# A change to a kernel

A Trainium2 kernel in raw Bass. Each change is traced through the code before it is run; then its result is given, and at the end why.

## The inputs

From the reference program:

~~~python
kernel_name = 'mk_conv_seq_d2_conv_nchw256_r4_4a30dc'
~~~

The reference program's inputs, by name, type and shape:

~~~text
x: float32 [8, 64, 32, 32]
L0_conv_ln1_scale: float32 [64]
L0_conv_ln1_bias: float32 [64]
L0_conv_w_qkv: float32 [64, 192]
L0_conv_b_qkv: float32 [192]
L0_conv_w_proj: float32 [64, 64]
L0_conv_b_proj: float32 [64]
L0_conv_rel_bias_table: float32 [225, 8]
L0_conv_ln2_scale: float32 [64]
L0_conv_ln2_bias: float32 [64]
L0_conv_w_mlp1: float32 [64, 256]
L0_conv_b_mlp1: float32 [256]
L0_conv_w_mlp2: float32 [256, 64]
L0_conv_b_mlp2: float32 [64]
L1_conv_pw1_w: float32 [64, 64]
L1_conv_pw1_b: float32 [64]
L1_conv_fc1_w: float32 [128, 64]
L1_conv_fc1_b: float32 [128]
L1_conv_fc2_w: float32 [64, 128]
L1_conv_fc2_b: float32 [64]
L1_conv_off_w: float32 [6, 64]
L1_conv_off_b: float32 [6]
L1_conv_dw3: float32 [64, 1, 3, 3]
L1_conv_dw5: float32 [64, 1, 5, 5]
L1_conv_dw7: float32 [64, 1, 7, 7]
L1_conv_pw_w: float32 [64, 192]
L1_conv_pw_b: float32 [64]
~~~

## The kernel

This version passes the check below. Parts that the changes do not touch are left out, as marked.

~~~python
import numpy as np
import concourse.bass as bass
from concourse import mybir
from contextlib import ExitStack
B, C, H, W = 8, 64, 32, 32
WS, NH, HD = 8, 8, 8
NB4 = B // 2
PIX = H * W
COLS = NB4 * PIX
G = 512
NG = COLS // G
NW = G // (WS * WS)
T = WS * WS
HIDDEN = 4 * C
KS = C // 2
KERNELS = (3, 5, 7)
TAP = 7
PAD = TAP // 2
PATCH = WS * (2 * WS - 1)
PW = W + 2 * PAD
PIMG = PW * (H + 2 * PAD)
SHIFTS = 128 // KS
NKT = (TAP + 1) // SHIFTS * TAP
SIMG = PW * (PIMG // PW - (SHIFTS - 1))
NTAP = NKT * 2
GATES = ((0, NB4 // 2), (NB4 // 2, NB4 // 2))
EPS1 = 1e-5
SCALE = float(HD) ** -0.5
# ... lines 29 to 41 left out
_CONST = {
# ... lines 43 to 56 left out
_AT, _n = {}, 0
for _k, _v in _CONST.items():
    _AT[_k] = (_n, _n + _v.shape[1])
    _n += _v.shape[1]
NCONST = _n
NFIRST = _AT["average"][1]
_WEIGHTS = {"vec": 16, "proj_w": 128, "mlp2_w": 2 * C, "pw1_w": 128, "fc1_w": 2 * C, "fc2_w": C, "off_w": 6,
            "off_bias": 6, "fc2_bias": C, "fuse_w": 3 * C, "taps": 3 * NTAP}
_RAW = {"qkv": 3 * 128, "proj": 128, "mlp1": 2 * HIDDEN}
def _columns(sizes):
    at, n = {}, 0
    for name, size in sizes.items():
        at[name] = (n, n + size)
        n += size
    return at, n
_WAT, NWEIGHT = _columns(_WEIGHTS)
_RAT, NRAW = _columns(_RAW)
def _constants():
    return np.ascontiguousarray(np.concatenate([np.asarray(v, np.float32) for v in _CONST.values()], axis=1))
def conv_seq_kernel(nc, d, out):
    F32, F32R = mybir.dt.float32, mybir.dt.float32r
    ALU, ACT, AX = mybir.AluOpType, mybir.ActivationFunctionType, mybir.AxisListType
    ctx = ExitStack()
    with ctx:
        attention_memory = ExitStack()
        def sb(name, shape, dt=F32, stack=ctx):
            return stack.enter_context(nc.sbuf_tensor(name, shape, dt))
        def sem(name):
            return ctx.enter_context(nc.semaphore(name))
        consts = sb("consts", [128, NCONST])
        def const(name):
            a, b = _AT[name]
            return consts[:, a:b]
        x = sb("x", [128, COLS])
        x1 = sb("x1", [128, COLS])
        x2 = x
        normed2 = sb("normed2", [128, COLS])
        weights = sb("weights", [128, NWEIGHT])
        def weight(name):
            a, b = _WAT[name]
            return weights[:, a:b]
        vec = weight("vec")
# ... lines 99 to 102 left out
        taps = weight("taps").rearrange("p (m t) -> p m t", t=NTAP)
        fc2_bias, off_bias = weight("fc2_bias")[0:B], weight("off_bias")
        qkv_w = sb("qkv_w", [128, 3, 128])
        mlp1_w = sb("mlp1_w", [128, 2, HIDDEN])
        qkv_bias = sb("qkv_bias", [128, 3])
        q_bias = sb("q_bias", [128, 1])
        proj_bias = sb("proj_bias", [128, 1])
# ... lines 110 to 113 left out
        square, logvar = square_logvar[:, 0, :], square_logvar[:, 1, :]
        square_logvar2 = sb("square_logvar2", [128, 2, G])
        square2, logvar2 = square_logvar2[:, 0, :], square_logvar2[:, 1, :]
# ... lines 117 to 123 left out
        def at(name, shape, dt=F32):
            return sb(name, shape, dt, attention_memory)
        q_heads = at("q_heads", [128, 2, NW, NH, T])
# ... lines 127 to 135 left out
        q, k, normed, rstd = (at(n, [128, G]) for n in ("q", "k", "normed", "rstd"))
        attended, projected, rstd2 = (at(n, [128, G]) for n in ("attended", "projected", "rstd2"))
        inv_sum = at("inv_sum", [128, 4 * T])
        raw = probs[:].rearrange("p w n -> p (w n)")[:, 0:NRAW]
        qkv_raw, proj_raw, mlp1_raw = (raw[:, a:b] for a, b in _RAT.values())
        qkv_raw = qkv_raw.rearrange("p (i o) -> p i o", i=3)
        mlp1_raw = mlp1_raw.rearrange("p (b f) -> p b f", b=2)
        attention_memory.close()
        images = sb("images", [128, 2, NB4, PIMG], F32R)
        shifted = sb("shifted", [128, 2, 2, SIMG], F32R)
        conv_w0 = sb("conv_w0", [128, 2, NKT, 128], F32R)
        before_v = 4 * NW * NH * T + 4 * NW * 128 + 3 * NH * T + 128
        small = sb("small", [128, before_v - 2 * NB4 * PIMG - 4 * SIMG - 2 * NKT * 128])
        hidden = sb("hidden", [128, 2, 4, G])
        conv_w1 = sb("conv_w1", [128, 2, NKT, 128], F32R)
        conv_w = (conv_w0, conv_w1)
        whole_w = sb("whole_w", [128, 2, NKT, 128])
        product5 = sb("product5", [128, 2, 5 * 2, C])
        product3 = sb("product3", [128, 2, 3 * 2, C])
        tap_w = small[:, 0:3 * B * NTAP].rearrange("p (m b t) -> p m b t", m=3, b=B)
        ones = small[:, 3 * B * NTAP:3 * B * NTAP + 128]
        def gate_memory(space, nb):
            n, a0, out = 2 * nb, 0, {}
            for name, shape in (("off_products", (n, 6)), ("greater", (n, C)), ("equal", (n, C)), ("diag", (n, C)),
                                ("score_rep", (SHIFTS, KS)), ("live", (3, n, NTAP)), ("score_row", (C,)), ("offset", (n, 6)),
                                ("gain", (n, 6)), ("shift", (n, 6)), ("pooled", (2, nb)), ("fc1_out", (n,)), ("score_col", (n,)), ("rank", (n,))):
                size = int(np.prod(shape))
                dims = " ".join("abc"[:len(shape)])
                out[name] = space[:, a0:a0 + size].rearrange(f"p ({dims}) -> p {dims}", **dict(zip("abc", shape)))
                a0 += size
            return out
        gates = (gate_memory(whole_w[:, 1].rearrange("p t o -> p (t o)"), GATES[0][1]), gate_memory(x1[:], GATES[1][1]))
        psum = ctx.enter_context(nc.psum_tensor("psum", [128, 8, 512], F32))
        NORM, MISC0, MISC1, MAX0, PROB0, PV = 0, 1, 2, 3, 5, 7
        S = {n: sem(n) for n in (
            "zeroed", "eps_set", "center_in", "consts_in", "x_first", "x_rest", "qkv_in", "raw_in", "weights_in", "rel_in",
            "pe_qkv_bias", "dv_qkv_bias", "qkv_ready", "pe_biases", "weights_ready", "dv_rel_high", "rel_ready",
            "pe_xc", "pe_var", "pe_q", "pe_k", "pe_v", "pe_max", "pe_maxt", "pe_scores", "pe_pv", "pe_proj", "pe_xc2", "pe_var2",
            "ac_sq", "ac_log", "ac_rstd", "ac_q", "ac_k", "ac_v", "ac_probs", "ac_proj", "ac_sq2", "ac_log2", "ac_rstd2",
            "dv_normed", "dv_qb", "dv_kh", "dv_kb", "po_qh", "dv_max", "dv_maxt", "dv_minus", "dv_inv", "dv_att", "dv_x1", "dv_normed2",
# ... lines 176 to 179 left out
        HIDDEN0, MLP, PW1, GATE, CONV0 = 3, 1, (7, 2), 0, 3
        def x_view(g, s):
            base = g * G + s * (G // 2)
            return x[:, bass.ds(base, G // 2)].rearrange("p (a w b) -> p w a b", a=WS, b=WS)
        def stripe(t, s):
            return t[:, s * (G // 2):(s + 1) * (G // 2)].rearrange("p (w a b) -> p w a b", a=WS, b=WS)
# ... lines 186 to 196 left out
            tap = tap.rearrange("p b (h x) -> p (b h) x", h=NKT // TAP)[:, :, 2 * o:2 * (TAP - o)]
            return tap.unsqueeze(3).to_broadcast(shape), fuse_w[:, m, :].unsqueeze(1).unsqueeze(1).to_broadcast(shape)
        GATE_STEPS, GATE_PE, GATE_ACT = 19, 3, 4
        block = ctx.enter_context(nc.Block())
        @block.sync
        def _(sp):
            def load_x(b4, columns, done):
                for bh in range(2):
                    sp.dma_start(x[bh * C:(bh + 1) * C, b4 * PIX + columns.start:b4 * PIX + columns.stop],
                                 d["x"][bh * NB4 + b4, :, columns]).then_inc(done, 16)
            load_x(0, slice(0, G), S["x_first"])
            sp.dma_start(consts[:, NFIRST:], d["consts"][:, NFIRST:]).then_inc(S["consts_in"], 16)
            side = 2 * WS - 1
            run = ((WS - 1) * side + WS) * NH
            for n, name in enumerate(("rel_flipped", "rel_table")):
                src = bass.AP(d[name].tensor, d[name].offset, [[side * NH, WS], [NH, WS], [1, run]])
                sp.dma_start(rel_raw[:, n, :, :].rearrange("p f h -> p (f h)")[:, 0:run], src).then_inc(S["rel_in"], 16)
            load_x(0, slice(G, PIX), S["x_rest"])
            for b4 in range(1, NB4):
                load_x(b4, slice(0, PIX), S["x_rest"])
            def copy_images(b4, bh):
                sp.wait_ge(S["po_images"], NB4 + 2 * b4 + 2)
                for r in range(SHIFTS):
                    src = images[bh * C:bh * C + KS, :, bass.ds(b4, 1), r * PW:r * PW + SIMG].rearrange("p l b f -> p (l b) f")
                    sp.dma_start(shifted[r * KS:(r + 1) * KS, bh, :, :].bitcast(F32), src.bitcast(F32)).then_inc(S[f"shift_in{bh}"], 16)
            def store(b4, bh):
                sp.wait_ge(S["dv_result"], 2 * b4 + bh + 1)
                sp.dma_start(out[bass.ds(bh * NB4 + b4, 1), :, :].rearrange("b c f -> (b c) f"),
                             x2[bh * C:(bh + 1) * C, bass.ds(b4 * PIX, PIX)]).then_inc(S["out_done"], 16)
            copy_images(0, 0)
            copy_images(0, 1)
            with sp.Fori(0, NB4 - 1) as i:
                for bh in range(2):
                    sp.wait_ge(S["pe_conv"], 2 * i + bh + 1)
                    copy_images(i + 1, bh)
                    store(i, bh)
            for bh in range(2):
                store(NB4 - 1, bh)
            sp.wait_ge(S["out_done"], 16 * B)
        @block.gpsimd
        def _(pool):
            pool.memset(q_blocks[:].bitcast(F32), 0.0).then_inc(S["zeroed"], 1)
            for t in (v_blocks[:], k_blocks[:], gaps[:]):
                pool.memset(t, 0.0).then_inc(S["zeroed"], 1)
            pool.memset(ones8[:], 1.0).then_inc(S["zeroed"], 1)
            def q_head(n, par):
                if not (isinstance(n, int) and n < 2):
                    pool.wait_ge(S["pe_scores"], NW * (n - 1))
                pool.wait_ge(S["ac_q"], n + 1)
                shape = [128, NW // 2, NH, T]
                for s in range(2):
                    r = slice(s * NW // 2, (s + 1) * NW // 2)
                    some = q[:].rearrange("p (w t) -> p w t", t=T)[:, r]
                    pool.tensor_tensor(q_heads[:, par, r], some.unsqueeze(2).to_broadcast(shape),
                                       const("head_of_channel").unsqueeze(1).unsqueeze(3).to_broadcast(shape),
                                       ALU.mult).then_inc(S["po_qh"], 1)
            pool.wait_ge(S["consts_in"], 16)
            q_head(0, 0)
            q_head(1, 1)
            with pool.Fori(0, NG // 2 - 1) as i:
                q_head(2 * i + 2, 0)
                q_head(2 * i + 3, 1)
            pool.wait_ge(S["pe_scores"], NW * NG)
            for b4 in range(NB4):
                for part in range(2):
                    ins = pool.memset(images[:, part, b4, :].bitcast(F32), 0.0)
                ins.then_inc(S["po_images"], 1)
            pool.wait_ge(S["pe_pv"], 2 * NG)
            pool.memset(ones, 1.0).then_inc(S["zeroed"], 1)
            def low_image(n, b4, half):
                pool.wait_ge(S["ac_relu"], n + 1)
                pool.tensor_tensor(image_rows(1, n, b4, half), relu_out[:, half, :].rearrange("p (y x) -> p y x", x=W),
                                   image_rows(0, n, b4, half).bitcast(F32), ALU.subtract).then_inc(S["po_images"], 1)
            def products(b4, bh):
                u = 2 * b4 + bh
                if u >= 2:
                    pool.wait_ge(S["low_weights"], u - 1)
                pool.tensor_tensor(taps_window(whole_w[:, bh], 2), *factors(b4, bh, 2), ALU.mult).then_inc(S["po_product"], 1)
                if u > 0:
                    pool.wait_ge(S["dv_whole"], u)
                pool.tensor_tensor(product3[:], *factors(b4, bh, 0), ALU.mult).then_inc(S["po_product"], 1)
# ... lines 278 to 283 left out
                    low_image(2 * b4 + half, b4, half)
            low_image(NG - 4, NB4 - 2, 0)
            pool.wait_ge(S["gate_dve"], GATE_STEPS)
            products(0, 0)
            low_image(NG - 3, NB4 - 2, 1)
            products(0, 1)
            low_image(NG - 2, NB4 - 1, 0)
# ... lines 291 to 300 left out
        NBLOCKS, NZERO = 3, 6
        @block.scalar
        def _(act):
            act.dma_start(consts[:, 0:NFIRST], d["consts"][:, 0:NFIRST]).then_inc(S["center_in"], 16)
            act.dma_start(vec, d["weights"][:, 0:_WAT["vec"][1]]).then_inc(S["qkv_in"], 16)
            nqkv = _RAT["qkv"][1]
            act.dma_start(raw[:, 0:nqkv], d["raw"][:, 0:nqkv]).then_inc(S["qkv_in"], 16)
            act.dma_start(raw[:, nqkv:], d["raw"][:, nqkv:]).then_inc(S["raw_in"], 16)
            act.dma_start(weights[:, _WAT["vec"][1]:], d["weights"][:, _WAT["vec"][1]:]).then_inc(S["weights_in"], 16)
            def square_of_centered(n):
                act.wait_ge(S["pe_xc"], n + 1)
                act.activation(square, psum[:, NORM, :], ACT.Square).then_inc(S["ac_sq"], 1)
            def inverse_deviation(n):
                act.wait_ge(S["pe_var"], n + 1)
                act.activation(logvar, psum[:, MISC0, :], ACT.Ln, bias=eps[:, 0:1]).then_inc(S["ac_log"], 1)
                act.wait_ge(S["ac_log"], n + 1)
                act.activation(rstd[:], logvar, ACT.Exp, scale=-0.5).then_inc(S["ac_rstd"], 1)
            def evacuate_qkv(n, par):
                act.wait_ge(S["pe_q"], n + 1)
                if not (isinstance(n, int) and n == 0):
                    act.wait_ge(S["po_qh"], 2 * n)
                act.activation(q[:], psum[:, MISC0, :], ACT.Identity, bias=q_bias[:, 0:1], scale=SCALE).then_inc(S["ac_q"], 1)
                act.wait_ge(S["pe_k"], n + 1)
                act.activation(k[:], psum[:, MISC1, :], ACT.Identity, bias=qkv_bias[:, 1:2]).then_inc(S["ac_k"], 1)
                act.wait_ge(S["pe_v"], n + 1)
                vb = v_blocks[:, par, :].rearrange("p (w two h e) -> p w two h e", two=2, h=NH, e=32)
                vp = psum[:, MAX0 + 1, :].rearrange("p (w b h e) -> p w b h e", b=2, h=NH, e=HD)
                for odd in range(2):
                    for bh in range(2):
                        act.copy(vb[bh * C:(bh + 1) * C, :, odd, :, bh * HD:(bh + 1) * HD],
                                 vp[odd * T:(odd + 1) * T, :, bh, :, :]).then_inc(S["ac_v"], 1)
            def exponentials(g, w):
                act.wait_ge(S["pe_scores"], NW * g + w + 1)
                act.activation(probs[:, w, :], psum[:, PROB0 + w % 2, :], ACT.Exp).then_inc(S["ac_probs"], 1)
            def evacuate_projection(c):
                act.wait_ge(S["pe_proj"], c + 1)
                act.activation(projected[:], psum[:, MISC1, :], ACT.Identity, bias=proj_bias[:, 0:1]).then_inc(S["ac_proj"], 1)
            def square_of_centered2(c):
                act.wait_ge(S["pe_xc2"], c + 1)
                act.activation(square2, psum[:, NORM, :], ACT.Square).then_inc(S["ac_sq2"], 1)
            def inverse_deviation2(c):
                act.wait_ge(S["pe_var2"], c + 1)
                act.activation(logvar2, psum[:, MISC1, :], ACT.Ln, bias=eps[:, 0:1]).then_inc(S["ac_log2"], 1)
                act.wait_ge(S["ac_log2"], c + 1)
                act.activation(rstd2[:], logvar2, ACT.Exp, scale=-0.5).then_inc(S["ac_rstd2"], 1)
            def step(g, nxt, prev, par):
                if nxt is not None:
                    square_of_centered(nxt)
                exponentials(g, 0)
                exponentials(g, 1)
                if nxt is not None:
                    inverse_deviation(nxt)
                exponentials(g, 2)
                if prev is not None:
                    evacuate_projection(prev)
                exponentials(g, 3)
                if nxt is not None:
                    evacuate_qkv(nxt, 1 - par)
                exponentials(g, 4)
                if prev is not None:
                    square_of_centered2(prev)
                exponentials(g, 5)
                if prev is not None:
                    inverse_deviation2(prev)
                exponentials(g, 6)
                exponentials(g, 7)
            act.add_instruction(mybir.InstLoadActFuncSet(name=nc.get_next_instruction_name(), engine=mybir.EngineType.Activation, act_func_set_id=6))
            square_of_centered(0)
            act.wait_ge(S["eps_set"], 1)
            inverse_deviation(0)
            act.wait_ge(S["qkv_ready"], 1)
            act.wait_ge(S["zeroed"], NBLOCKS)
            evacuate_qkv(0, 0)
            act.wait_ge(S["weights_ready"], 1)
            step(0, 1, None, 0)
            with act.Fori(0, NG // 2 - 1) as i:
                step(2 * i + 1, 2 * i + 2, 2 * i, 1)
                step(2 * i + 2, 2 * i + 3, 2 * i + 1, 0)
            step(NG - 1, None, NG - 2, 1)
            def gelu(n, par, blocks=range(4)):
                for m in blocks:
                    act.wait_ge(S["pe_mlp1"], 4 * n + m + 1)
                    act.activation(hidden[:, par, m, :], psum[:, HIDDEN0 + m, :], ACT.Gelu,
                                   bias=mlp1_bias[:, m % 2:m % 2 + 1]).then_inc(S["ac_gelu"], 1)
# ... lines 385 to 404 left out
            def high_weights(u, bh):
                act.wait_ge(S["dv_whole"], u + 1)
                if not (isinstance(u, int) and u < 2):
                    act.wait_ge(S["pe_conv"], u - 1)
                act.copy(conv_w[bh][:, 0], whole_w[:, bh]).then_inc(S["ac_high"], 1)
            gelu(0, 0)
            evacuate_projection(NG - 1)
            act.wait_ge(S["pe_pv"], 2 * NG)
            gelu(1, 1, range(0, 2))
            square_of_centered2(NG - 1)
            gelu(1, 1, range(2, 4))
# ... lines 416 to 439 left out
                    high_weights(2 * b4 + bh, bh)
        @block.tensor
        def _(pe):
            def centered(n):
                for s in range(2):
                    ins = pe.matmul(psum[:, NORM, s * 256:(s + 1) * 256], const("center"), x_view(n, s), start=True, stop=True)
                ins.then_inc(S["pe_xc"], 1)
            def variance(n, first=False):
                pe.wait_ge(S["ac_sq"], n + 1)
                if not first:
                    pe.wait_ge(S["dv_maxt"], n)
                pe.matmul(psum[:, MISC0, :], const("average"), square, start=True, stop=True).then_inc(S["pe_var"], 1)
            def qkv(n, first=False, second=False):
                pe.wait_ge(S["dv_normed"], n + 1)
                pe.matmul(psum[:, MISC0, :], qkv_w[:, 0, :], normed[:], start=True, stop=True).then_inc(S["pe_q"], 1)
                if not (first or second):
                    pe.wait_ge(S["ac_proj"], n - 1)
                pe.matmul(psum[:, MISC1, :], qkv_w[:, 1, :], normed[:], start=True, stop=True).then_inc(S["pe_k"], 1)
                if not first:
                    pe.wait_ge(S["dv_max"], NW * n)
                for m in range(4):
                    ins = pe.matmul(psum[:, MAX0 + 1, m * 128:(m + 1) * 128], normed[:, m * 128:(m + 1) * 128],
                                    qkv_w[:, 2, :], start=True, stop=True)
                ins.then_inc(S["pe_v"], 1)
            def scores_for_max(n, w):
                if w == 0:
                    pe.wait_ge(S["dv_qb"], n + 1)
                    pe.wait_ge(S["dv_kh"], n + 1)
                if w == 1:
                    pe.wait_ge(S["ac_v"], 4 * (n + 1))
                if w >= 2:
                    pe.wait_ge(S["dv_max"], NW * n + w - 1)
                pe.matmul(psum[:, MAX0 + w % 2, :], q_blocks[:, w, :], k_heads[:, w, :, :], start=True, stop=False)
                pe.matmul(psum[:, MAX0 + w % 2, :], reverse[:], rel[:, 0, :], start=False, stop=True).then_inc(S["pe_max"], 1)
            def transpose_maxima(n):
                pe.wait_ge(S["dv_max"], NW * (n + 1))
                pe.wait_ge(S["ac_q"], n + 1)
                pe.matmul(psum[0:C, MISC0, 0:128], maxima[:], const("ident"), start=True, stop=True).then_inc(S["pe_maxt"], 1)
            def scores(g, w, par):
                if w == 0:
                    pe.wait_ge(S["dv_kb"], g + 1)
                    pe.wait_ge(S["po_qh"], 2 * g + 1)
                    pe.wait_ge(S["dv_minus"], g + 1)
                if not (isinstance(g, int) and NW * g + w < 2):
                    pe.wait_ge(S["ac_probs"], NW * g + w - 1)
                if w == NW // 2:
                    pe.wait_ge(S["po_qh"], 2 * g + 2)
                bank = psum[:, PROB0 + w % 2, :]
                pe.matmul(bank, k_blocks[:, par, w, :], q_heads[:, par, w, :, :], start=True, stop=False)
                pe.matmul(bank, reverse[:], rel[:, 1, :], start=False, stop=False)
                pe.matmul(bank, pick[:, w, :], minus_max[:, :, :], start=False, stop=True).then_inc(S["pe_scores"], 1)
# ... lines 491 to 508 left out
            def projection(c):
                pe.wait_ge(S["dv_att"], 2 * (c + 1))
                pe.matmul(psum[:, MISC1, :], proj_w, attended[:], start=True, stop=True).then_inc(S["pe_proj"], 1)
            def centered2(c):
                pe.wait_ge(S["dv_x1"], c + 1)
                pe.matmul(psum[:, NORM, :], const("center"), x1[:, bass.ds(c * G, G)], start=True, stop=True).then_inc(S["pe_xc2"], 1)
            def variance2(c):
                pe.wait_ge(S["ac_sq2"], c + 1)
                if not (isinstance(c, int) and c >= NG - 2):
                    pe.wait_ge(S["ac_k"], c + 3)
                else:
                    pe.wait_ge(S["ac_proj"], c + 1)
                pe.matmul(psum[:, MISC1, :], const("average"), square2, start=True, stop=True).then_inc(S["pe_var2"], 1)
            def step(g, nxt, prev, par):
                if nxt is not None:
                    centered(nxt)
                scores(g, 0, par)
                scores(g, 1, par)
                if nxt is not None:
                    variance(nxt)
                scores(g, 2, par)
                if prev is not None:
                    projection(prev)
                scores(g, 3, par)
                if nxt is not None:
                    qkv(nxt, second=isinstance(nxt, int) and nxt == 1)
                scores(g, 4, par)
                weighted_values(g, 0, par)
                if prev is not None:
                    centered2(prev)
                scores(g, 5, par)
                if prev is not None:
                    variance2(prev)
                if nxt is not None:
                    for w in range(2):
                        scores_for_max(nxt, w)
                scores(g, 6, par)
                if nxt is not None:
                    for w in range(2, 4):
                        scores_for_max(nxt, w)
                scores(g, 7, par)
                if nxt is not None:
                    for w in range(4, 8):
                        scores_for_max(nxt, w)
                weighted_values(g, 1, par)
                if nxt is not None:
                    transpose_maxima(nxt)
            pe.wait_ge(S["center_in"], 16)
            pe.wait_ge(S["x_first"], 32)
            centered(0)
            pe.wait_ge(S["qkv_in"], 32)
            for m in range(3):
                ins = pe.matmul(psum[:, PV, m:m + 1], qkv_raw[:, m, :], vec[:, 1:2], start=True, stop=True)
            ins.then_inc(S["pe_qkv_bias"], 1)
            variance(0, first=True)
            pe.wait_ge(S["qkv_ready"], 1)
            qkv(0, first=True)
            pe.wait_ge(S["raw_in"], 16)
            for f in range(2):
                pe.matmul(psum[:, PV, 3 + f:4 + f], mlp1_raw[:, 0, f * 128:(f + 1) * 128], vec[:, 3:4], start=True, stop=True)
            pe.matmul(psum[:, PV, 5:6], proj_raw, qkv_bias[:, 2:3], start=True, stop=True).then_inc(S["pe_biases"], 1)
            pe.wait_ge(S["rel_ready"], 1)
            for w in range(NW):
                scores_for_max(0, w)
            transpose_maxima(0)
            pe.wait_ge(S["weights_in"], 16)
            pe.wait_ge(S["weights_ready"], 1)
            pe.wait_ge(S["x_rest"], 32 * NB4)
            step(0, 1, None, 0)
# ... lines 578 to 581 left out
            def mlp1(n, blocks=range(4)):
                pe.wait_ge(S["dv_normed2"], n + 1)
                for m in blocks:
                    bh, f = m // 2, m % 2
                    if not (isinstance(n, int) and n == 0):
                        pe.wait_ge(S["ac_gelu"], 4 * n + m - 3)
                    pe.matmul(psum[:, HIDDEN0 + m, :], mlp1_w[:, bh, f * 128:(f + 1) * 128], normed2[:, bass.ds(n * G, G)],
                              start=True, stop=True).then_inc(S["pe_mlp1"], 1)
            def mlp2(n, par):
                if not (isinstance(n, int) and n == 0):
                    pe.wait_ge(S["ac_mlp"], n)
                for f in range(2):
                    for bh in range(2):
                        if f == 0:
                            pe.wait_ge(S["ac_gelu"], 4 * n + 2 * bh + 2)
                        ins = pe.matmul(psum[bh * C:(bh + 1) * C, MLP, :], mlp2_w[:, f, :], hidden[:, par, 2 * bh + f, :],
                                        start=f == 0, stop=f == 1)
                ins.then_inc(S["pe_mlp2"], 1)
# ... lines 600 to 669 left out
        @block.vector
        def _(dve):
            dve.memset(eps[:], EPS1).then_inc(S["eps_set"], 1)
            dve.wait_ge(S["qkv_in"], 32)
            dve.tensor_scalar(qkv_w[:], qkv_raw, vec[:, 0:1], None, ALU.mult)
            dve.wait_ge(S["pe_qkv_bias"], 1)
            dve.tensor_tensor(qkv_bias[:], psum[:, PV, 0:3], vec[:, 4:7], ALU.add).then_inc(S["dv_qkv_bias"], 1)
            dve.wait_ge(S["dv_qkv_bias"], 1)
            dve.tensor_scalar(q_bias[:], qkv_bias[:, 0:1], SCALE, None, ALU.mult).then_inc(S["qkv_ready"], 1)
            def other_weights():
                dve.wait_ge(S["raw_in"], 16)
                dve.tensor_scalar(mlp1_w[:], mlp1_raw, vec[:, 2:3], None, ALU.mult)
                dve.wait_ge(S["pe_biases"], 1)
                dve.tensor_tensor(mlp1_bias[:], psum[:, PV, 3:5], vec[:, 11:13], ALU.add)
                dve.tensor_tensor(proj_bias[:], psum[:, PV, 5:6], vec[:, 7:8], ALU.add).then_inc(S["weights_ready"], 1)
            def patches(n):
                return rel_raw[:, n, :, :].rearrange("p (a b) h -> p h a b", a=WS)[:, :, :, 0:WS]
            def split_bias():
                dve.wait_ge(S["rel_in"], 32)
                dve.wait_ge(S["consts_in"], 16)
                for n in range(2):
                    ins = dve.tensor_copy(rel[0:T, n, :].rearrange("p (h a b) -> p h a b", h=NH, a=WS), patches(n))
                ins.then_inc(S["dv_rel_high"], 1)
                dve.tensor_copy(reverse[:], const("reverse"))
                dve.tensor_tensor(pick[:], const("window_of_row").unsqueeze(2).to_broadcast([128, NW, 128]),
                                  const("same_half").unsqueeze(1).to_broadcast([128, NW, 128]), ALU.mult)
                dve.wait_ge(S["dv_rel_high"], 1)
                for n in range(2):
                    high = rel[0:T, n, :].bitcast(F32).rearrange("p (h a b) -> p h a b", h=NH, a=WS)
                    ins = dve.tensor_tensor(rel[T:128, n, :].rearrange("p (h a b) -> p h a b", h=NH, a=WS),
                                            patches(n), high, ALU.subtract)
                ins.then_inc(S["rel_ready"], 1)
            def normalise(n):
                dve.wait_ge(S["ac_rstd"], n + 1)
                dve.tensor_tensor(normed[:], psum[:, NORM, :], rstd[:], ALU.mult).then_inc(S["dv_normed"], 1)
            def q_block(n):
                dve.wait_ge(S["ac_q"], n + 1)
                for bh in range(2):
                    r = slice(bh * C, (bh + 1) * C)
                    ins = dve.tensor_copy(q_blocks[r, :, bh * T:(bh + 1) * T], q[r, :].rearrange("p (w t) -> p w t", t=T))
                ins.then_inc(S["dv_qb"], 1)
# ... lines 711 to 726 left out
            def spread_maxima(n):
                dve.wait_ge(S["pe_maxt"], n + 1)
                dve.tensor_scalar(maxima_t[0:C, :], psum[0:C, MISC0, 0:T], -1.0, None, ALU.mult)
                dve.tensor_scalar(maxima_t[C:128, :], psum[0:C, MISC0, T:2 * T], -1.0, None, ALU.mult).then_inc(S["dv_maxt"], 1)
                dve.wait_ge(S["dv_maxt"], n + 1)
                dve.tensor_tensor(minus_max[:], maxima_t[:].unsqueeze(1).to_broadcast([128, NH, T]),
                                  const("head_of_row").unsqueeze(2).to_broadcast([128, NH, T]), ALU.mult).then_inc(S["dv_minus"], 1)
            def divide_by_sums(g, quad):
                dve.wait_ge(S["pe_pv"], 2 * g + quad + 1)
                dve.reciprocal(inv_sum[:], psum[:, PV, 256:512]).then_inc(S["dv_inv"], 1)
                dve.wait_ge(S["dv_inv"], 2 * g + quad + 1)
                for j in range(4):
                    for p in range(4):
                        w = 4 * quad + p
                        ins = dve.tensor_tensor(attended[32 * j:32 * j + 32, w * T:(w + 1) * T],
                                                psum[32 * p:32 * p + 32, PV, j * T:(j + 1) * T],
                                                inv_sum[32 * p:32 * p + 32, j * T:(j + 1) * T], ALU.mult)
                ins.then_inc(S["dv_att"], 1)
            def add_residual(c):
                dve.wait_ge(S["ac_proj"], c + 1)
                for s in range(2):
                    o = x1[:, bass.ds(c * G + s * 256, 256)].rearrange("p (w a b) -> p w a b", a=WS, b=WS)
                    ins = dve.tensor_tensor(o, stripe(projected, s), x_view(c, s), ALU.add)
                ins.then_inc(S["dv_x1"], 1)
            def normalise2(c):
                dve.wait_ge(S["ac_rstd2"], c + 1)
                dve.tensor_tensor(normed2[:, bass.ds(c * G, G)], psum[:, NORM, :], rstd2[:], ALU.mult).then_inc(S["dv_normed2"], 1)
            def step(g, nxt, prev, par):
                if nxt is not None:
                    normalise(nxt)
                if prev is not None:
                    add_residual(prev)
                if nxt is not None:
                    q_block(nxt)
                    k_head(nxt)
                    k_block(nxt, 1 - par)
                divide_by_sums(g, 0)
                if nxt is not None:
                    take_maximum(nxt, 0)
                    take_maximum(nxt, 1)
                if prev is not None:
                    normalise2(prev)
                if nxt is not None:
                    for w in range(2, NW):
                        take_maximum(nxt, w)
                    spread_maxima(nxt)
                divide_by_sums(g, 1)
            split_bias()
            normalise(0)
            dve.wait_ge(S["zeroed"], NBLOCKS)
            q_block(0)
            k_head(0)
# ... lines 779 to 943 left out
def _pack(sizes, parts):
    at, n = _columns(sizes)
    packed = np.zeros((128, n), np.float32)
    for name, blocks in parts.items():
        for row, column, v in blocks:
            v = v.reshape(len(v), -1)
            packed[row:row + v.shape[0], at[name][0] + column:at[name][0] + column + v.shape[1]] = v
    return packed
def _layout(inputs):
# ... lines 953 to 960 left out
    w_qkv, w_proj, w_mlp1 = a[L0 + "w_qkv"].reshape(C, 3, C), a[L0 + "w_proj"], a[L0 + "w_mlp1"]
    halves = (0, C)
# ... lines 963 to 967 left out
    vec = [(r, 0, by_channel) for r in halves] + [(0, 11, a[L0 + "b_mlp1"].reshape(2, 128).T), (0, 13, a[L1 + "fc1_b"].reshape(128, 1))]
    table = a[L0 + "rel_bias_table"]
    return {
# ... lines 971 to 985 left out
        "raw": _pack(_RAW, {
            "qkv": [(r, i * 128 + r, w_qkv[:, i]) for r in halves for i in range(3)],
            "proj": [(r, r, w_proj) for r in halves],
            "mlp1": [(r, r // C * HIDDEN, w_mlp1) for r in halves],
        }),
        "rel_flipped": table[::-1], "rel_table": table,
    }
def kernel(**inputs):
# ... lines 994 to 997 left out
    for name, v in _layout(inputs).items():
        v = np.ascontiguousarray(v)
        arrays[f"in_{name}"] = v
        args[name] = nc.dram_tensor(f"in_{name}", v.shape, mybir.dt.from_np(v.dtype), kind="ExternalInput").ap()
    out = nc.dram_tensor("out", (B, C, PIX), mybir.dt.float32, kind="ExternalOutput").ap()
# ... lines 1003 to 1006 left out
~~~

## The check

Each version is built for the chip and then run in the instruction-level simulator with its race detector on. The run must end, and the outputs must be finite and agree with the reference within bounds. A version can fail by a data race, a semaphore race, a deadlock, NaN or inf, wrong values, a read of memory that it has not written, or a refusal by the build. The simulator fills memory that was never written with NaN and refuses most reads of bytes that still belong to an earlier tile.

## Change 1, to the kernel above

~~~diff
--- before.py
+++ after.py
@@ -59,10 +59,9 @@
     _AT[_k] = (_n, _n + _v.shape[1])
     _n += _v.shape[1]
 NCONST = _n
-NFIRST = _AT["average"][1]
 _WEIGHTS = {"vec": 16, "proj_w": 128, "mlp2_w": 2 * C, "pw1_w": 128, "fc1_w": 2 * C, "fc2_w": C, "off_w": 6,
             "off_bias": 6, "fc2_bias": C, "fuse_w": 3 * C, "taps": 3 * NTAP}
-_RAW = {"qkv": 3 * 128, "proj": 128, "mlp1": 2 * HIDDEN}
+_RAW = {"qkv": 3 * 128, "proj": 128, "mlp1": HIDDEN}
 def _columns(sizes):
     at, n = {}, 0
     for name, size in sizes.items():
@@ -71,6 +70,7 @@
     return at, n
 _WAT, NWEIGHT = _columns(_WEIGHTS)
 _RAT, NRAW = _columns(_RAW)
+NFIRST = _AT["average"][1]
 def _constants():
     return np.ascontiguousarray(np.concatenate([np.asarray(v, np.float32) for v in _CONST.values()], axis=1))
 def conv_seq_kernel(nc, d, out):
@@ -84,13 +84,13 @@
         def sem(name):
             return ctx.enter_context(nc.semaphore(name))
         consts = sb("consts", [128, NCONST])
+        center_average = sb("center_average", [128, 2, 128], F32R)
         def const(name):
             a, b = _AT[name]
             return consts[:, a:b]
         x = sb("x", [128, COLS])
         x1 = sb("x1", [128, COLS])
         x2 = x
-        normed2 = sb("normed2", [128, COLS])
         weights = sb("weights", [128, NWEIGHT])
         def weight(name):
             a, b = _WAT[name]
@@ -103,7 +103,7 @@
         taps = weight("taps").rearrange("p (m t) -> p m t", t=NTAP)
         fc2_bias, off_bias = weight("fc2_bias")[0:B], weight("off_bias")
         qkv_w = sb("qkv_w", [128, 3, 128])
-        mlp1_w = sb("mlp1_w", [128, 2, HIDDEN])
+        mlp1_w = sb("mlp1_w", [128, 2, HIDDEN], F32R)
         qkv_bias = sb("qkv_bias", [128, 3])
         q_bias = sb("q_bias", [128, 1])
         proj_bias = sb("proj_bias", [128, 1])
@@ -136,10 +136,11 @@
         q, k, normed, rstd = (at(n, [128, G]) for n in ("q", "k", "normed", "rstd"))
         attended, projected, rstd2 = (at(n, [128, G]) for n in ("attended", "projected", "rstd2"))
         inv_sum = at("inv_sum", [128, 4 * T])
+        parts = at("parts", [128, 2, G], F32R)
+        normed2 = at("normed2", [128, 2, COLS], F32R)
         raw = probs[:].rearrange("p w n -> p (w n)")[:, 0:NRAW]
         qkv_raw, proj_raw, mlp1_raw = (raw[:, a:b] for a, b in _RAT.values())
         qkv_raw = qkv_raw.rearrange("p (i o) -> p i o", i=3)
-        mlp1_raw = mlp1_raw.rearrange("p (b f) -> p b f", b=2)
         attention_memory.close()
         images = sb("images", [128, 2, NB4, PIMG], F32R)
         shifted = sb("shifted", [128, 2, 2, SIMG], F32R)
@@ -147,6 +148,7 @@
         before_v = 4 * NW * NH * T + 4 * NW * 128 + 3 * NH * T + 128
         small = sb("small", [128, before_v - 2 * NB4 * PIMG - 4 * SIMG - 2 * NKT * 128])
         hidden = sb("hidden", [128, 2, 4, G])
+        gate0_memory = sb("gate0_memory", [128, 1600])
         conv_w1 = sb("conv_w1", [128, 2, NKT, 128], F32R)
         conv_w = (conv_w0, conv_w1)
         whole_w = sb("whole_w", [128, 2, NKT, 128])
@@ -164,12 +166,13 @@
                 out[name] = space[:, a0:a0 + size].rearrange(f"p ({dims}) -> p {dims}", **dict(zip("abc", shape)))
                 a0 += size
             return out
-        gates = (gate_memory(whole_w[:, 1].rearrange("p t o -> p (t o)"), GATES[0][1]), gate_memory(x1[:], GATES[1][1]))
+        gates = (gate_memory(gate0_memory[:], GATES[0][1]), gate_memory(x1[:], GATES[1][1]))
         psum = ctx.enter_context(nc.psum_tensor("psum", [128, 8, 512], F32))
         NORM, MISC0, MISC1, MAX0, PROB0, PV = 0, 1, 2, 3, 5, 7
         S = {n: sem(n) for n in (
             "zeroed", "eps_set", "center_in", "consts_in", "x_first", "x_rest", "qkv_in", "raw_in", "weights_in", "rel_in",
-            "pe_qkv_bias", "dv_qkv_bias", "qkv_ready", "pe_biases", "weights_ready", "dv_rel_high", "rel_ready",
+            "pe_qkv_bias", "dv_qkv_bias", "qkv_ready", "pe_biases", "weights_ready", "dv_rel_high", "rel_ready", "dv_center", "dv_scaled", "dv_high",
+            "ac_x", "ac_x1", "x_low", "square_low", "x1_low", "square2_low", "dv_whole2", "dv_high2",
             "pe_xc", "pe_var", "pe_q", "pe_k", "pe_v", "pe_max", "pe_maxt", "pe_scores", "pe_pv", "pe_proj", "pe_xc2", "pe_var2",
             "ac_sq", "ac_log", "ac_rstd", "ac_q", "ac_k", "ac_v", "ac_probs", "ac_proj", "ac_sq2", "ac_log2", "ac_rstd2",
             "dv_normed", "dv_qb", "dv_kh", "dv_kb", "po_qh", "dv_max", "dv_maxt", "dv_minus", "dv_inv", "dv_att", "dv_x1", "dv_normed2",
@@ -197,6 +200,14 @@
             tap = tap.rearrange("p b (h x) -> p (b h) x", h=NKT // TAP)[:, :, 2 * o:2 * (TAP - o)]
             return tap.unsqueeze(3).to_broadcast(shape), fuse_w[:, m, :].unsqueeze(1).unsqueeze(1).to_broadcast(shape)
         GATE_STEPS, GATE_PE, GATE_ACT = 19, 3, 4
+        def low_part(engine, whole, high, low):
+            return engine.tensor_tensor(low, whole, high.bitcast(F32), ALU.subtract)
+        def low_of_x(engine, n):
+            for s in range(2):
+                ins = low_part(engine, x_view(n, s), stripe(parts[:, 0, :], s), stripe(parts[:, 1, :], s))
+            ins.then_inc(S["x_low"], 1)
+        def low_of_square(engine):
+            low_part(engine, square, parts[:, 0, :], parts[:, 1, :]).then_inc(S["square_low"], 1)
         block = ctx.enter_context(nc.Block())
         @block.sync
         def _(sp):
@@ -239,23 +250,46 @@
             for t in (v_blocks[:], k_blocks[:], gaps[:]):
                 pool.memset(t, 0.0).then_inc(S["zeroed"], 1)
             pool.memset(ones8[:], 1.0).then_inc(S["zeroed"], 1)
-            def q_head(n, par):
+            def q_head(n, par, s):
                 if not (isinstance(n, int) and n < 2):
                     pool.wait_ge(S["pe_scores"], NW * (n - 1))
                 pool.wait_ge(S["ac_q"], n + 1)
                 shape = [128, NW // 2, NH, T]
-                for s in range(2):
-                    r = slice(s * NW // 2, (s + 1) * NW // 2)
-                    some = q[:].rearrange("p (w t) -> p w t", t=T)[:, r]
-                    pool.tensor_tensor(q_heads[:, par, r], some.unsqueeze(2).to_broadcast(shape),
-                                       const("head_of_channel").unsqueeze(1).unsqueeze(3).to_broadcast(shape),
-                                       ALU.mult).then_inc(S["po_qh"], 1)
+                r = slice(s * NW // 2, (s + 1) * NW // 2)
+                some = q[:].rearrange("p (w t) -> p w t", t=T)[:, r]
+                pool.tensor_tensor(q_heads[:, par, r], some.unsqueeze(2).to_broadcast(shape),
+                                   const("head_of_channel").unsqueeze(1).unsqueeze(3).to_broadcast(shape),
+                                   ALU.mult).then_inc(S["po_qh"], 1)
+            def low_of_x1(c):
+                pool.wait_ge(S["ac_x1"], c + 1)
+                low_part(pool, x1[:, bass.ds(c * G, G)], parts[:, 0, :], parts[:, 1, :]).then_inc(S["x1_low"], 1)
+            def low_of_square2(c):
+                pool.wait_ge(S["ac_sq2"], c + 1)
+                low_part(pool, square2, parts[:, 0, :], parts[:, 1, :]).then_inc(S["square2_low"], 1)
+            def step(nxt, prev, par):
+                if nxt is not None:
+                    pool.wait_ge(S["ac_x"], nxt + 1)
+                    low_of_x(pool, nxt)
+                    pool.wait_ge(S["ac_sq"], nxt + 1)
+                    low_of_square(pool)
+                if prev is not None:
+                    low_of_x1(prev)
+                if nxt is not None:
+                    q_head(nxt, 1 - par, 0)
+                if prev is not None:
+                    low_of_square2(prev)
+                if nxt is not None:
+                    q_head(nxt, 1 - par, 1)
             pool.wait_ge(S["consts_in"], 16)
-            q_head(0, 0)
-            q_head(1, 1)
+            q_head(0, 0, 0)
+            q_head(0, 0, 1)
+            step(1, None, 0)
             with pool.Fori(0, NG // 2 - 1) as i:
-                q_head(2 * i + 2, 0)
-                q_head(2 * i + 3, 1)
+                step(2 * i + 2, 2 * i, 1)
+                step(2 * i + 3, 2 * i + 1, 0)
+            step(None, NG - 2, 1)
+            low_of_x1(NG - 1)
+            low_of_square2(NG - 1)
             pool.wait_ge(S["pe_scores"], NW * NG)
             for b4 in range(NB4):
                 for part in range(2):
@@ -284,6 +318,7 @@
                     low_image(2 * b4 + half, b4, half)
             low_image(NG - 4, NB4 - 2, 0)
             pool.wait_ge(S["gate_dve"], GATE_STEPS)
+            pool.wait_ge(S["pe_mlp1"], 4 * NG)
             products(0, 0)
             low_image(NG - 3, NB4 - 2, 1)
             products(0, 1)
@@ -307,8 +342,13 @@
             act.dma_start(raw[:, 0:nqkv], d["raw"][:, 0:nqkv]).then_inc(S["qkv_in"], 16)
             act.dma_start(raw[:, nqkv:], d["raw"][:, nqkv:]).then_inc(S["raw_in"], 16)
             act.dma_start(weights[:, _WAT["vec"][1]:], d["weights"][:, _WAT["vec"][1]:]).then_inc(S["weights_in"], 16)
+            def high_of_x(n):
+                for s in range(2):
+                    ins = act.copy(stripe(parts[:, 0, :], s), x_view(n, s))
+                ins.then_inc(S["ac_x"], 1)
             def square_of_centered(n):
                 act.wait_ge(S["pe_xc"], n + 1)
+                act.activation(parts[:, 0, :], psum[:, NORM, :], ACT.Square)
                 act.activation(square, psum[:, NORM, :], ACT.Square).then_inc(S["ac_sq"], 1)
             def inverse_deviation(n):
                 act.wait_ge(S["pe_var"], n + 1)
@@ -335,8 +375,12 @@
             def evacuate_projection(c):
                 act.wait_ge(S["pe_proj"], c + 1)
                 act.activation(projected[:], psum[:, MISC1, :], ACT.Identity, bias=proj_bias[:, 0:1]).then_inc(S["ac_proj"], 1)
+            def high_of_x1(c):
+                act.wait_ge(S["dv_x1"], c + 1)
+                act.copy(parts[:, 0, :], x1[:, bass.ds(c * G, G)]).then_inc(S["ac_x1"], 1)
             def square_of_centered2(c):
                 act.wait_ge(S["pe_xc2"], c + 1)
+                act.activation(parts[:, 0, :], psum[:, NORM, :], ACT.Square)
                 act.activation(square2, psum[:, NORM, :], ACT.Square).then_inc(S["ac_sq2"], 1)
             def inverse_deviation2(c):
                 act.wait_ge(S["pe_var2"], c + 1)
@@ -345,6 +389,7 @@
                 act.activation(rstd2[:], logvar2, ACT.Exp, scale=-0.5).then_inc(S["ac_rstd2"], 1)
             def step(g, nxt, prev, par):
                 if nxt is not None:
+                    high_of_x(nxt)
                     square_of_centered(nxt)
                 exponentials(g, 0)
                 exponentials(g, 1)
@@ -354,6 +399,8 @@
                 if prev is not None:
                     evacuate_projection(prev)
                 exponentials(g, 3)
+                if prev is not None:
+                    high_of_x1(prev)
                 if nxt is not None:
                     evacuate_qkv(nxt, 1 - par)
                 exponentials(g, 4)
@@ -365,12 +412,15 @@
                 exponentials(g, 6)
                 exponentials(g, 7)
             act.add_instruction(mybir.InstLoadActFuncSet(name=nc.get_next_instruction_name(), engine=mybir.EngineType.Activation, act_func_set_id=6))
+            act.wait_ge(S["x_first"], 32)
+            high_of_x(0)
             square_of_centered(0)
             act.wait_ge(S["eps_set"], 1)
             inverse_deviation(0)
             act.wait_ge(S["qkv_ready"], 1)
             act.wait_ge(S["zeroed"], NBLOCKS)
             evacuate_qkv(0, 0)
+            act.wait_ge(S["x_rest"], 32 * NB4)
             act.wait_ge(S["weights_ready"], 1)
             step(0, 1, None, 0)
             with act.Fori(0, NG // 2 - 1) as i:
@@ -409,6 +459,7 @@
                 act.copy(conv_w[bh][:, 0], whole_w[:, bh]).then_inc(S["ac_high"], 1)
             gelu(0, 0)
             evacuate_projection(NG - 1)
+            high_of_x1(NG - 1)
             act.wait_ge(S["pe_pv"], 2 * NG)
             gelu(1, 1, range(0, 2))
             square_of_centered2(NG - 1)
@@ -440,15 +491,18 @@
                     high_weights(2 * b4 + bh, bh)
         @block.tensor
         def _(pe):
+            def over_channels(bank, which):
+                for part in range(2):
+                    ins = pe.matmul(psum[:, bank, :], center_average[:, which, :], parts[:, part, :], start=part == 0, stop=part == 1)
+                return ins
             def centered(n):
-                for s in range(2):
-                    ins = pe.matmul(psum[:, NORM, s * 256:(s + 1) * 256], const("center"), x_view(n, s), start=True, stop=True)
-                ins.then_inc(S["pe_xc"], 1)
+                pe.wait_ge(S["x_low"], n + 1)
+                over_channels(NORM, 0).then_inc(S["pe_xc"], 1)
             def variance(n, first=False):
-                pe.wait_ge(S["ac_sq"], n + 1)
+                pe.wait_ge(S["square_low"], n + 1)
                 if not first:
                     pe.wait_ge(S["dv_maxt"], n)
-                pe.matmul(psum[:, MISC0, :], const("average"), square, start=True, stop=True).then_inc(S["pe_var"], 1)
+                over_channels(MISC0, 1).then_inc(S["pe_var"], 1)
             def qkv(n, first=False, second=False):
                 pe.wait_ge(S["dv_normed"], n + 1)
                 pe.matmul(psum[:, MISC0, :], qkv_w[:, 0, :], normed[:], start=True, stop=True).then_inc(S["pe_q"], 1)
@@ -510,15 +564,15 @@
                 pe.wait_ge(S["dv_att"], 2 * (c + 1))
                 pe.matmul(psum[:, MISC1, :], proj_w, attended[:], start=True, stop=True).then_inc(S["pe_proj"], 1)
             def centered2(c):
-                pe.wait_ge(S["dv_x1"], c + 1)
-                pe.matmul(psum[:, NORM, :], const("center"), x1[:, bass.ds(c * G, G)], start=True, stop=True).then_inc(S["pe_xc2"], 1)
+                pe.wait_ge(S["x1_low"], c + 1)
+                over_channels(NORM, 0).then_inc(S["pe_xc2"], 1)
             def variance2(c):
-                pe.wait_ge(S["ac_sq2"], c + 1)
+                pe.wait_ge(S["square2_low"], c + 1)
                 if not (isinstance(c, int) and c >= NG - 2):
                     pe.wait_ge(S["ac_k"], c + 3)
                 else:
                     pe.wait_ge(S["ac_proj"], c + 1)
-                pe.matmul(psum[:, MISC1, :], const("average"), square2, start=True, stop=True).then_inc(S["pe_var2"], 1)
+                over_channels(MISC1, 1).then_inc(S["pe_var2"], 1)
             def step(g, nxt, prev, par):
                 if nxt is not None:
                     centered(nxt)
@@ -537,11 +591,11 @@
                 if prev is not None:
                     centered2(prev)
                 scores(g, 5, par)
+                if nxt is not None:
+                    for w in range(2):
+                        scores_for_max(nxt, w)
                 if prev is not None:
                     variance2(prev)
-                if nxt is not None:
-                    for w in range(2):
-                        scores_for_max(nxt, w)
                 scores(g, 6, par)
                 if nxt is not None:
                     for w in range(2, 4):
@@ -553,8 +607,7 @@
                 weighted_values(g, 1, par)
                 if nxt is not None:
                     transpose_maxima(nxt)
-            pe.wait_ge(S["center_in"], 16)
-            pe.wait_ge(S["x_first"], 32)
+            pe.wait_ge(S["dv_center"], 1)
             centered(0)
             pe.wait_ge(S["qkv_in"], 32)
             for m in range(3):
@@ -565,7 +618,7 @@
             qkv(0, first=True)
             pe.wait_ge(S["raw_in"], 16)
             for f in range(2):
-                pe.matmul(psum[:, PV, 3 + f:4 + f], mlp1_raw[:, 0, f * 128:(f + 1) * 128], vec[:, 3:4], start=True, stop=True)
+                pe.matmul(psum[:, PV, 3 + f:4 + f], mlp1_raw[0:C, f * 128:(f + 1) * 128], vec[0:C, 3:4], start=True, stop=True)
             pe.matmul(psum[:, PV, 5:6], proj_raw, qkv_bias[:, 2:3], start=True, stop=True).then_inc(S["pe_biases"], 1)
             pe.wait_ge(S["rel_ready"], 1)
             for w in range(NW):
@@ -585,8 +638,10 @@
                     bh, f = m // 2, m % 2
                     if not (isinstance(n, int) and n == 0):
                         pe.wait_ge(S["ac_gelu"], 4 * n + m - 3)
-                    pe.matmul(psum[:, HIDDEN0 + m, :], mlp1_w[:, bh, f * 128:(f + 1) * 128], normed2[:, bass.ds(n * G, G)],
-                              start=True, stop=True).then_inc(S["pe_mlp1"], 1)
+                    for part in range(2):
+                        ins = pe.matmul(psum[:, HIDDEN0 + m, :], mlp1_w[:, part, f * 128:(f + 1) * 128],
+                                        normed2[:, bh, bass.ds(n * G, G)], start=part == 0, stop=part == 1)
+                    ins.then_inc(S["pe_mlp1"], 1)
             def mlp2(n, par):
                 if not (isinstance(n, int) and n == 0):
                     pe.wait_ge(S["ac_mlp"], n)
@@ -670,6 +725,8 @@
         @block.vector
         def _(dve):
             dve.memset(eps[:], EPS1).then_inc(S["eps_set"], 1)
+            dve.wait_ge(S["center_in"], 16)
+            dve.tensor_copy(center_average[:].rearrange("p m c -> p (m c)"), consts[:, 0:NFIRST]).then_inc(S["dv_center"], 1)
             dve.wait_ge(S["qkv_in"], 32)
             dve.tensor_scalar(qkv_w[:], qkv_raw, vec[:, 0:1], None, ALU.mult)
             dve.wait_ge(S["pe_qkv_bias"], 1)
@@ -678,8 +735,12 @@
             dve.tensor_scalar(q_bias[:], qkv_bias[:, 0:1], SCALE, None, ALU.mult).then_inc(S["qkv_ready"], 1)
             def other_weights():
                 dve.wait_ge(S["raw_in"], 16)
-                dve.tensor_scalar(mlp1_w[:], mlp1_raw, vec[:, 2:3], None, ALU.mult)
                 dve.wait_ge(S["pe_biases"], 1)
+                dve.tensor_scalar(mlp1_raw, mlp1_raw, vec[:, 2:3], None, ALU.mult).then_inc(S["dv_scaled"], 1)
+                dve.wait_ge(S["dv_scaled"], 1)
+                dve.tensor_copy(mlp1_w[:, 0, :], mlp1_raw).then_inc(S["dv_high"], 1)
+                dve.wait_ge(S["dv_high"], 1)
+                low_part(dve, mlp1_raw, mlp1_w[:, 0, :], mlp1_w[:, 1, :])
                 dve.tensor_tensor(mlp1_bias[:], psum[:, PV, 3:5], vec[:, 11:13], ALU.add)
                 dve.tensor_tensor(proj_bias[:], psum[:, PV, 5:6], vec[:, 7:8], ALU.add).then_inc(S["weights_ready"], 1)
             def patches(n):
@@ -750,7 +811,17 @@
                 ins.then_inc(S["dv_x1"], 1)
             def normalise2(c):
                 dve.wait_ge(S["ac_rstd2"], c + 1)
-                dve.tensor_tensor(normed2[:, bass.ds(c * G, G)], psum[:, NORM, :], rstd2[:], ALU.mult).then_inc(S["dv_normed2"], 1)
+                dve.tensor_tensor(rstd2[:], psum[:, NORM, :], rstd2[:], ALU.mult).then_inc(S["dv_whole2"], 1)
+                dve.wait_ge(S["dv_whole2"], c + 1)
+                for bh in range(2):
+                    r = slice(bh * C, (bh + 1) * C)
+                    ins = dve.tensor_copy(normed2[r, bh, bass.ds(c * G, G)], rstd2[r, :])
+                ins.then_inc(S["dv_high2"], 1)
+                dve.wait_ge(S["dv_high2"], c + 1)
+                for bh in range(2):
+                    r, other = slice(bh * C, (bh + 1) * C), slice((1 - bh) * C, (2 - bh) * C)
+                    ins = low_part(dve, rstd2[r, :], normed2[r, bh, bass.ds(c * G, G)], normed2[other, bh, bass.ds(c * G, G)])
+                ins.then_inc(S["dv_normed2"], 1)
             def step(g, nxt, prev, par):
                 if nxt is not None:
                     normalise(nxt)
@@ -771,7 +842,11 @@
                         take_maximum(nxt, w)
                     spread_maxima(nxt)
                 divide_by_sums(g, 1)
+            dve.wait_ge(S["ac_x"], 1)
+            low_of_x(dve, 0)
             split_bias()
+            dve.wait_ge(S["ac_sq"], 1)
+            low_of_square(dve)
             normalise(0)
             dve.wait_ge(S["zeroed"], NBLOCKS)
             q_block(0)
@@ -986,7 +1061,7 @@
         "raw": _pack(_RAW, {
             "qkv": [(r, i * 128 + r, w_qkv[:, i]) for r in halves for i in range(3)],
             "proj": [(r, r, w_proj) for r in halves],
-            "mlp1": [(r, r // C * HIDDEN, w_mlp1) for r in halves],
+            "mlp1": [(r, 0, w_mlp1) for r in halves],
         }),
         "rel_flipped": table[::-1], "rel_table": table,
     }
~~~

### Trace

1. The hunks, in order.
   - `NFIRST` moves below; `_RAW["mlp1"]` becomes `HIDDEN` wide.
   - `center_average` [128,2,128] F32R is added; the old `normed2` goes; `mlp1_w` becomes F32R.
   - `parts` [128,2,512] and `normed2` [128,2,4096] F32R join the attention stack; `gate0_memory` [128,1600] replaces `whole_w[:, 1]` as gate 0 space.
   - New semaphores: `dv_center`, `dv_scaled`, `dv_high`, `ac_x`, `ac_x1`, `x_low`, `square_low`, `x1_low`, `square2_low`, `dv_whole2`, `dv_high2`.
   - Helpers `low_part`, `low_of_x`, `low_of_square`.
   - GpSimd: `q_head` is split by `s`; a `step` writes the low parts; a `pe_mlp1` wait precedes `products(0, 0)`.
   - ScalarE: `high_of_x`, `high_of_x1`, and squares into `parts[:, 0, :]`.
   - TensorE: `over_channels` into NORM, MISC0, MISC1; `variance2` moves behind two `scores_for_max`; the start waits change; `mlp1` has two matmuls per bank.
   - VectorE: the `center_average` copy, the split `mlp1_w`, the two-part `normalise2`, and low parts for group 0.
   - Host packing of `mlp1` at column 0.

2. Sizes. `NFIRST = _AT["average"][1]` still precedes its uses. The copy `center_average[:].rearrange("p m c -> p (m c)")` is 256 columns, so `consts[:, 0:NFIRST]` must be 256; the first two constants are in left-out lines. Gate 0 with n = 4 needs 24 + 768 + 128 + 336 + 64 + 72 + 16 = 1408 floats, within 1600. `small` is 22144 - 11552 - 5320 - 3584 = 1688 floats, above the 800 used. The whole SBUF total cannot be formed, since `_CONST` and several allocations are left out.

3. Is `parts` reused safely in the steady state? For g = 1, nxt = 2, prev = 0: ScalarE `high_of_x(2)` follows `inverse_deviation(1)`, which waited `pe_var` >= 2, so TensorE has finished reading `parts`. `square_of_centered(2)` waits `pe_xc` >= 3 before overwriting. `high_of_x1(0)` follows `inverse_deviation(2)` with its `pe_var` wait. `square_of_centered2(0)` waits `pe_xc2`. The next `high_of_x(3)` follows `inverse_deviation2(0)`, which waited `pe_var2`. GpSimd reads of `parts[:, 0, :]` precede the `*_low` increments that TensorE waits on. This ring is ordered at each handover.

4. Does the GpSimd order block the steady loop? Its order is `ac_x`, `ac_sq`, `ac_x1`, q half 0 (`ac_q`), `ac_sq2`, q half 1. ScalarE emits in the same sequence: x, squares, `high_of_x1`, `evacuate_qkv`, `square_of_centered2`. `scores(g, 4)` needs `po_qh` >= 2g+2, produced in the previous GpSimd step. The pairs agree: GpSimd `step(2 * i + 2, 2 * i, 1)` matches ScalarE `step(2 * i + 1, 2 * i + 2, 2 * i, 1)`. The moved `scores_for_max(nxt, 0..1)` need `dv_qb`, `dv_kh` and `ac_v`, all emitted before ScalarE's `inverse_deviation2`. No cycle appears here.

5. `normalise2` now reads and writes `rstd2` on VectorE with waits on `dv_whole2` and `dv_high2` at c+1, one increment per call, so same-engine reads follow their writes. The two SBUF inputs of its `low_part` both start at partition 64·bh, the same quadrant. The next ScalarE write of `rstd2` is behind TensorE's `transpose_maxima`, which waits on `dv_max` counts that VectorE issues after `normalise2`. That hazard is shut.

6. `other_weights`: the in-place scale of `mlp1_raw` moves behind `dve.wait_ge(S["pe_biases"], 1)`, so the bias matmuls, which read `mlp1_raw[0:C, ...]`, are over first. The inner `dv_scaled` and `dv_high` waits order scale, high copy and low part.

7. The prologue, by engine, since group 0's low part has a different producer. GpSimd's first low part is `step(1, None, 0)`, waiting `ac_x` >= 2, and it stands after `q_head(0, 0, 0)`, which waits `ac_q` >= 1. So the first increment of `x_low` has to come from VectorE's `low_of_x(dve, 0)`.

8. TensorE's printed start is `pe.wait_ge(S["dv_center"], 1)`, then `centered(0)`. Its first line is now `pe.wait_ge(S["x_low"], n + 1)`, that is `x_low` >= 1. Only after that call come `pe.wait_ge(S["qkv_in"], 32)` and the three matmuls into `psum[:, PV, m:m + 1]`, whose last carries `.then_inc(S["pe_qkv_bias"], 1)`. Waits on a queue hold everything behind them, so `pe_qkv_bias` stays 0 until `x_low` is 1.

9. VectorE's printed start: memset of `eps`; wait `center_in` 16; copy with `dv_center`; wait `qkv_in` 32; the scale into `qkv_w`; then `dve.wait_ge(S["pe_qkv_bias"], 1)`. This is in the plain body, not inside a deferred function. The calls `dve.wait_ge(S["ac_x"], 1)` and `low_of_x(dve, 0)` stand far below, just before `split_bias()`.

10. Values at the stop: `dv_center` = 1, `qkv_in` = 32, `ac_x` = 1 (ScalarE's `high_of_x(0)` needs only `x_first` >= 32), `x_low` = 0, `pe_qkv_bias` = 0. VectorE waits for TensorE's `pe_qkv_bias`; TensorE waits for VectorE's `x_low`. Could another engine break it? ScalarE is next in `square_of_centered(0)`, waiting `pe_xc` >= 1, which is TensorE's. GpSimd finishes its memsets and waits on `ac_q`. Sync's loads increment other semaphores and its `copy_images` waits on `po_images`. `x_low` is a new name, incremented only in `low_of_x`, and its diff calls are GpSimd's `step` and the single VectorE one. Nothing can raise it.

11. Was the earlier order free of this cycle? In the passing version `centered(0)` waited only on `center_in` and `x_first`, both DMA counts, so TensorE reached the bias matmuls without VectorE. The new dependency on VectorE is what closes the loop. TensorE's reorder window, per the Trainium skill's TensorE page, pulls only LDWEIGHTS ahead while matmuls stay in program order, so the bias matmuls cannot slip past.

12. Weighing. The cycle of steps 8 to 10 depends on no timing and is met in the first microseconds, before any output. `parts` shows no race on the printed lines, and SBUF space remains unsummed. Unseen bodies such as `gate` and `take_maximum` cannot run before it. The forecast is that the run stops with VectorE on `pe_qkv_bias` and TensorE on `x_low`.

Verdict before the run: it deadlocks (chance of passing: 3 in 100).

### Result

The version deadlocked.

~~~text
DeadlockException: Deadlock detected!
simulate(): machine quiescent with 38 timeline(s) still parked — deadlock:
  core 0 I-194: parked on SemWait { wait: SyncWait { sync_type: semaphore, id: 143, ant_name: Some("ac_q"), wait_mode: sem_ge_imm, wait_value: Some(1), wait_reg: None }, receive_overhead_ns: 35 }
  core 0 I-2084: parked on SemWait { wait: SyncWait { sync_type: semaphore, id: 110, ant_name: Some("pe_qkv_bias"), wait_mode: sem_ge_imm, wait_value: Some(1), wait_reg: None }, receive_overhead_ns: 7 }
[cut]
~~~

## Trying a fix

Step 10 of the trace found this fault. The message's wait for `pe_qkv_bias` at 1 is VectorE's, and `ac_q` at 1 matches GpSimd's `q_head(0, 0, 0)`; TensorE's wait on `x_low` lies in the cut part. A repair must raise `x_low` before VectorE waits for `pe_qkv_bias`.

~~~diff
--- before.py
+++ after.py
@@ -728,4 +728,6 @@
             dve.wait_ge(S["center_in"], 16)
             dve.tensor_copy(center_average[:].rearrange("p m c -> p (m c)"), consts[:, 0:NFIRST]).then_inc(S["dv_center"], 1)
+            dve.wait_ge(S["ac_x"], 1)
+            low_of_x(dve, 0)
             dve.wait_ge(S["qkv_in"], 32)
             dve.tensor_scalar(qkv_w[:], qkv_raw, vec[:, 0:1], None, ALU.mult)
@@ -843,6 +845,4 @@
                     spread_maxima(nxt)
                 divide_by_sums(g, 1)
-            dve.wait_ge(S["ac_x"], 1)
-            low_of_x(dve, 0)
             split_bias()
             dve.wait_ge(S["ac_sq"], 1)
~~~

`low_of_x(dve, 0)` then needs only `ac_x`, which rests on the `x_first` loads, so `centered(0)` and the bias matmuls can run. `low_of_square(dve)` can stay: `split_bias` needs only loads, and `ac_sq` follows `pe_xc`. No count or space total changes. The remaining risk is a second fault that the early stop hid, above all the overlay of `gate0_memory`, `hidden`, `parts` and `normed2`, whose offsets rest on left-out lines. Chance of passing: 80 in 100.

The patched version passed the check.

The pass confirms that the loop is gone and that the overlays hold in the simulator; the patched version was not run on a chip. It cures the fault, at the price that VectorE's `qkv_w` scale now stands behind `ac_x`. "must raise `x_low` before" is too strong: TensorE's bias matmuls could instead precede `centered(0)`.

## Why change 1 failed

The rule that decides the case comes from the code: instructions behind an unmet wait on a queue do not run, so two queues that each hold the other's producer behind a wait never move. Before the change `centered(0)` waited on DMA counts alone, and that protected these lines. A chip would hang too (not run); the Trainium skill's page on debugging hangs lists unsatisfiable semaphore waits as a cause.

The trace in hindsight. The forecast was right, and steps 8 to 10 decided it. Recounted and correct: 1408 floats of gate space, 1688 for `small`, `qkv_in` at 32 from two loads. Step 5's closing reason is too broad: in the last step `nxt` is None, so no printed `transpose_maxima` follows `normalise2(NG - 2)`, and the last write of `rstd2` has to be ordered by other waits. That closing also rests on `dv_max` increments in the left-out `take_maximum`. Step 2 left the SBUF total and the 256-column width open; the failing run shows that the build got past both, while the ring of step 3 beyond group 0 was never reached in it. The patched version keeps those lines and ran clean in the simulator.

To carry over. When a change gives an engine a new wait on another engine's result, walk both queues from the top and check that the producing call stands before any wait that the consumer's later instructions must satisfy.
